# A change to a kernel

A Trainium2 kernel in raw Bass. Each change is traced through the code before it is run; then its result is given, and at the end why.

## The inputs

From the reference program:

~~~python
kernel_name = 'mk_conv_preact_d4_conv_nhwc256_r4_08f536'
~~~

The reference program's inputs, by name, type and shape:

~~~text
x: float32 [8, 16, 16, 64]
L0_conv_weight: float32 [144, 16, 16]
L0_conv_bias: float32 [16, 16]
L0_conv_gamma: float32 [16]
L0_conv_beta: float32 [16]
L0_conv_alpha: float32 [1]
L1_conv_Wq: float32 [64, 64]
L1_conv_Wk: float32 [64, 64]
L1_conv_Wv: float32 [64, 64]
L1_conv_w_lr: float32 [64]
L1_conv_w_forget: float32 [64]
L1_conv_w_eta: float32 [64]
L1_conv_w1_0: float32 [64, 128]
L1_conv_w2_0: float32 [128, 64]
L1_conv_w1_1: float32 [64, 128]
L1_conv_w2_1: float32 [128, 64]
L2_conv_W_qkv: float32 [192, 64]
L3_conv_in_w: float32 [64, 192]
L3_conv_in_b: float32 [192]
L3_conv_out_w: float32 [64, 64]
L3_conv_out_b: float32 [64]
L3_conv_gamma: float32 [64]
L3_conv_beta: float32 [64]
~~~

## The kernel

This version passes the check below. Parts that the changes do not touch are left out, as marked.

~~~python
from contextlib import ExitStack
import numpy as np
import concourse.bass as bass
from concourse import mybir
F32 = mybir.dt.float32
BF16 = mybir.dt.bfloat16
ALU = mybir.AluOpType
ACT = mybir.ActivationFunctionType
AX_X = mybir.AxisListType.X
B, H, W, C = 8, 16, 16, 64
BH, J = 2, 4
HW = H * W
POS = J * HW
NT = 2 * POS
P = 128
E1 = 128
NS = H
TOK = B * W
NK = 9
PADW = H + 6
NHD = 8
BANK = 512
GEPS = 1e-5
GC = 0.044715
GS = float(np.sqrt(2.0 / np.pi))
FILL = (1, 1, 1, 2)
POOL_SET = {"inv512": 1, "xpad": 2, "zero": 3, "bd": 10, "kv": 12, "scan": 16}
GRAD_SCALE = 2.0 / (W * C)
MAX_LR = 0.1
CONST_COLS = {}
# ... lines 31 to 37 stand in the diff
    return at
NCONST = _const_layout()
PARAM_COLS = {}
def _param_layout():
    at = 0
    for name, width in (("conv_bias", 2), ("conv_gamma", 2), ("conv_beta", 2), ("conv_alpha", 1), ("wk", P), ("wv", P),
# ... lines 44 to 50 left out
def conv_attn_scan_kernel(nc, xs_d, band_d, const_d, param_d, out_d):
    ctx = ExitStack()
    with ctx:
        def sb(name, shape):
            return ctx.enter_context(nc.sbuf_tensor(name, shape, F32))
        sems = {}
        def sem(name):
            if name not in sems:
                sems[name] = ctx.enter_context(nc.semaphore(name))
            return sems[name]
        ps = ctx.enter_context(nc.psum_tensor("ps", [P, 8, BANK], F32))
        psf = ps[:, :, :].rearrange("p b n -> p (b n)")
        const = sb("const_sb", [P, NCONST])
        param = sb("param_sb", [P, NPARAM])
        def cst(name, rows=P):
            a, b = CONST_COLS[name]
            return const[0:rows, a:b]
        def par(name):
            a, b = PARAM_COLS[name]
            return param[:, a:b]
        ident = cst("ident")
# ... lines 72 to 84 left out
        arena_att = sb("arena_att", [P, 2 * J * PADW * PADW + 2 * POS + NK * P + 2 * P])
        conv_cols, mem_cols, att_cols = carve(arena_conv), carve(arena_mem), carve(arena_att)
        xs = sb("xs_sb", [P, 2, BANK])
        sq = sb("sq", [P, 2, BANK])
# ... lines 89 to 100 left out
        xc = sb("xc", [P, POS])
        xn = sb("xn", [P, POS])
# ... lines 103 to 106 left out
        qraw = sb("qraw", [P, POS])
        nrm = sb("nrm", [P, POS])
        qt = sb("qt", [P, POS])
        kbd = sb("kbd", [P, NS * TOK])
# ... lines 111 to 142 left out
        k_inv = sb("k_inv", [P, 2 * J * BH])
        q_inv = sb("q_inv", [P, 2 * J * BH])
# ... lines 145 to 160 left out
        hf = sb("hf", [P, POS])
# ... lines 162 to 165 left out
        prod = att_cols(2, POS)
        mx = att_cols(P)
# ... lines 168 to 196 stand in the diff
            return buf_cols.rearrange("p (j g w) -> p j g w", j=J, g=BH)[64 * b2:64 * b2 + 64, :, b2, :]
        block = ctx.enter_context(nc.Block())
        @block.sync
        def _(sp):
# ... lines 201 to 204 left out
            for q in range(2):
                sp.wait_ge(sem("xo_ready"), q + 1)
                sp.dma_start(out_d[:, q, :, :], xo[:, q, :, :]).then_inc(sem("out_done"), 16)
            sp.wait_ge(sem("out_done"), 32)
        @block.gpsimd
        def _(pool):
            pool.memset(inv512[:, :], 1.0 / 512.0).then_inc(sem("pool_set"), 1)
            pool.memset(xpad[:, :, :, :], 0.0).then_inc(sem("pool_set"), 1)
            pool.memset(zero[:, :], 0.0).then_inc(sem("pool_set"), 1)
            pool.memset(kbd[:, :], 0.0).then_inc(sem("pool_set"), 1)
            pool.memset(vbd[:, :], 0.0).then_inc(sem("pool_set"), 1)
            pool.memset(h1bd[:, :], 0.0).then_inc(sem("pool_set"), 1)
            pool.memset(rbd[:, :], 0.0).then_inc(sem("pool_set"), 1)
            pool.memset(dhbd[:, :], 0.0).then_inc(sem("pool_set"), 1)
            pool.memset(r_fbd[:, :], 0.0).then_inc(sem("pool_set"), 1)
            pool.memset(u_tok[:, 1, :], 0.0).then_inc(sem("pool_set"), 1)
            pool.memset(kpad[:, :, :, :], 0.0).then_inc(sem("pool_set"), 1)
            pool.memset(vpad[:, :, :, :], 0.0).then_inc(sem("pool_set"), 1)
            pool.wait_ge(sem("q_inv"), 1)
# ... lines 224 to 227 left out
            with pool.Fori(0, NS) as t:
# ... lines 229 to 232 left out
                pool.tensor_tensor(spread_now[:, :], cst("block_j"), lrh[:, bass.ds(t, 1)].broadcast_to([P, J]),
                                   ALU.mult).then_inc(sem("keep_now"), 1)
# ... lines 235 to 239 left out
                def kept_part(m, new, done):
                    pool.wait_ge(sem(new), t + 1)
                    pool.tensor_tensor(qe[:, m, :].rearrange("p (b d) -> p b d", b=8),
                                       we[:, m, :].rearrange("p (b d) -> p b d", b=8),
                                       keep_now[:, 0:8].unsqueeze(2).broadcast_to([P, 8, C]),
                                       ALU.mult).then_inc(sem(done), 1)
# ... lines 246 to 252 left out
                pool.tensor_tensor(q10[:, :].rearrange("p (j e) -> p j e", j=J), w10[:, :].rearrange("p (j e) -> p j e", j=J),
                                   keep_now[:, 8:12].unsqueeze(2).broadcast_to([P, J, E1]),
                                   ALU.mult).then_inc(sem("q_10"), 1)
                pool.wait_ge(sem("h1_tok"), t + 1)
                pool.tensor_tensor(h1_fbd[:, :].rearrange("p (j n) -> p j n", j=J),
# ... lines 258 to 265 stand in the diff
            act.activation(sq[:, :, :], xs[:, :, :], ACT.Square).then_inc(sem("sq0"), 1)
            act.wait_ge(sem("const_in"), 16)
            act.wait_ge(sem("gvar0"), 1)
            act.activation(gst[:, 3, :], gst[:, 2, :], ACT.Sqrt, bias=cst("eps")).then_inc(sem("gstd0"), 1)
            act.wait_ge(sem("cvar"), 1)
            act.activation(csm[:, 2, :], csm[:, 1, :], ACT.Sqrt, bias=cst("eps")).then_inc(sem("cstd"), 1)
            act.wait_ge(sem("caff"), 1)
            for m in range(2):
                act.activation(relu_p[:, m, :], ps[:, m, :], ACT.Relu, bias=csm[:, 5, m:m + 1], scale=csm[:, 4, m:m + 1])
                act.activation(relu_n[:, m, :], ps[:, m, :], ACT.Relu, bias=csm[:, 7, m:m + 1],
                               scale=csm[:, 6, m:m + 1]).then_inc(sem("relu"), 1)
            act.wait_ge(sem("x1_tp"), 1)
            act.activation(xc[:, :], psf[:, 2 * BANK:4 * BANK], ACT.Copy).then_inc(sem("x1_ready"), 1)
            act.wait_ge(sem("nvar"), 1)
            act.activation(nsm[:, 2, :], nsm[:, 1, :], ACT.Sqrt, bias=cst("eps")).then_inc(sem("nstd"), 1)
# ... lines 281 to 297 stand in the diff
            for b2 in range(BH):
                act.activation(vbd[:, :].rearrange("p (t j g w) -> p g t j w", t=NS, j=J, g=BH)[64 * b2:64 * b2 + 64, b2],
                               psf[64 * b2:64 * b2 + 64, 4 * BANK:6 * BANK].rearrange("p (j t w) -> p t j w", j=J, t=NS),
                               ACT.Copy).then_inc(sem("v_ready"), 1)
            for half, bank in ((0, 6), (1, 4)):
                act.wait_ge(sem("ktok_tp"), half + 1)
                act.activation(ktok[:, half * POS:(half + 1) * POS], psf[:, bank * BANK:(bank + 2) * BANK], ACT.Copy)\
                   .then_inc(sem("ktok_ready"), 1)
            with act.Fori(0, NS) as t:
                def hidden(i, done, ready, kept):
                    act.wait_ge(sem(done), t + 1)
                    act.activation(act_u[:, i, :], ps[:, 4, P * i:P * i + P], ACT.Gelu_apprx_tanh).then_inc(sem(ready), 1)
                    act.activation(z_sq[:, i, :], ps[:, 4, P * i:P * i + P], ACT.Square)
                    act.activation(z_cp[:, i, :], ps[:, 4, P * i:P * i + P], ACT.Copy).then_inc(sem(kept), 1)
# ... lines 312 to 344 left out
            act.wait_ge(sem("nvar"), 2)
            act.activation(nsm[:, 2, :], nsm[:, 1, :], ACT.Sqrt, bias=cst("eps")).then_inc(sem("nstd"), 1)
            act.wait_ge(sem("aqkv_done"), 1)
            act.activation(aq[:, :], psf[:, 0:2 * BANK], ACT.Copy).then_inc(sem("aq_ready"), 1)
            act.wait_ge(sem("pool_set"), POOL_SET["kv"])
            act.wait_ge(sem("aqkv_done"), 3)
            act.activation(vpad[:, :, 3:3 + H, 3:3 + W], bhw(psf[:, 4 * BANK:6 * BANK], J), ACT.Copy).then_inc(sem("av_ready"), 1)
            act.wait_ge(sem("sub_ready"), 1)
            act.activation(att[:, :, :], att[:, :, :], ACT.Exp, scale=float((C // NHD) ** -0.5)).then_inc(sem("exp_done"), 1)
            act.wait_ge(sem("att_ready"), 1)
            for n in range(NK):
                if n >= 2:
                    act.wait_ge(sem("att_tp"), n - 1)
                act.activation(attx[n % 2][:, :].rearrange("p (h d) -> p h d", d=C // NHD),
                               att[:, n, :].unsqueeze(2).broadcast_to([P, P, C // NHD]), ACT.Copy).then_inc(sem("attx_ready"), 1)
# ... lines 360 to 391 stand in the diff
            def link(ins):
                linked[0] += 1
                ins.then_inc(sem("dve_link"), 1)
                dve.wait_ge(sem("dve_link"), linked[0])
# ... lines 396 to 404 left out
            dve.wait_ge(sem("pool_set"), POOL_SET["xpad"])
# ... lines 406 to 435 left out
            def group_norm(n):
# ... lines 437 to 439 left out
                for j in range(J):
                    last = dve.bn_aggr(nmv[:, j, :], nst[:, j, :])
# ... lines 442 to 448 left out
                dve.tensor_tensor(nsm[:, 1, :], nsm[:, 1, :], nsm[:, 3, :], ALU.subtract).then_inc(sem("nvar"), 1)
                dve.wait_ge(sem("nstd"), n + 1)
                link(dve.reciprocal(nsm[:, 5, :], nsm[:, 2, :]))
                for j in range(J):
                    dve.tensor_scalar(xn[:, j * HW:(j + 1) * HW], xc[:, j * HW:(j + 1) * HW], nsm[:, 0, j:j + 1],
                                      nsm[:, 5, j:j + 1], ALU.subtract, ALU.mult).then_inc(sem("xn_ready"), 1)
            dve.wait_ge(sem("x1_ready"), 1)
            group_norm(0)
            for m, new, buf in ((0, "w20_new", we), (1, "w11_new", we), (2, "q_21", qe)):
                dve.tensor_copy(buf[:, m, :].rearrange("p (b d) -> p b d", b=8),
                                par("mats_e")[:, m * C:(m + 1) * C].unsqueeze(1).broadcast_to([P, 8, C])).then_inc(sem(new), 1)
            dve.tensor_copy(w10[:, :].rearrange("p (j e) -> p j e", j=J), par("w1_0").unsqueeze(1).broadcast_to([P, J, E1]))\
               .then_inc(sem("w10_new"), 1)
            dve.wait_ge(sem("gate_sig"), 1)
# ... lines 463 to 469 stand in the diff
                            k_inv[:, :].unsqueeze(2).broadcast_to([P, 2 * J * BH, C])).then_inc(sem("k_spread"), 1)
            dve.wait_ge(sem("coef_ps"), 1)
            for i, buf in ((0, eta_e), (1, keep_e)):
                dve.tensor_copy(buf[:, :].rearrange("p (t j g) -> p g j t", t=NS, j=J),
                                ps[:, 7, 128 * i:128 * i + 128].rearrange("p (g j t) -> p g j t", g=BH, j=J))
            for i, buf in ((0, eta_d), (1, keep_d)):
                dve.tensor_copy(buf[:, :].rearrange("p (t j) -> p j t", t=NS),
                                ps[:, 7, 256 + 64 * i:320 + 64 * i].rearrange("p (j t) -> p j t", j=J))
            dve.tensor_copy(lrn[:, :], ps[:, 7, 384:384 + NS])
# ... lines 479 to 510 stand in the diff
                       .then_inc(sem(y), 1)
                def slope_1(i, t2):
                    dve.wait_ge(sem(t2), t + 1)
                    dve.scalar_tensor_tensor(z_s1[:, i, :], z_t2[:, i, :], -1.0, z_cp[:, i, :], ALU.add, ALU.mult).then_inc(sem("slope"), 1)
# ... lines 515 to 522 left out
                def by_pair(out, col, tp, done, scale):
                    dve.wait_ge(sem(tp), t + 1)
                    dve.scalar_tensor_tensor(out[:, :].rearrange("p (j n) -> p j n", j=J),
                                             ps[:, 7, col:col + P].unsqueeze(1).broadcast_to([P, J, P]), scale,
                                             cst("block_j").unsqueeze(2).broadcast_to([P, J, P]), ALU.mult, ALU.mult)\
                       .then_inc(sem(done), 1)
                def updated(m, grad, q, done):
                    dve.wait_ge(sem(grad), t + (1 if m < 3 else 2))
                    dve.wait_ge(sem(q), t + 1)
                    if m < 3:
# ... lines 533 to 539 stand in the diff
                    last = dve.tensor_tensor(halves(h1bd[:, :], b2), halves(ps[:, 5, 0:P], b2),
# ... lines 541 to 548 stand in the diff
                slope_3(0)
                dve.wait_ge(sem("h1mv"), t + 1)
                dve.wait_ge(sem("h2_ps"), t + 1)
                for b2 in range(BH):
                    last = dve.tensor_tensor(halves(rbd[:, :], b2), halves(ps[:, 5, P:2 * P], b2), halves(h1mv[:, :], b2), ALU.add)
                last.then_inc(sem("r_ready"), 1)
# ... lines 555 to 559 left out
                dve.scalar_tensor_tensor(dz[:, 1, :], z_g[:, 1, :], 1.0, ps[:, 4, 2 * P:3 * P], ALU.add, ALU.mult).then_inc(sem("dz1_ready"), 1)
                by_pair(r_fbd, 2 * P, "r_tp", "r_fbd", lrn[:, bass.ds(t, 1)])
                dve.wait_ge(sem("r_ready"), t + 1)
                dve.wait_ge(sem("dh1_ps"), t + 1)
                for b2 in range(BH):
# ... lines 565 to 571 stand in the diff
                updated(1, "g11", "q_11", "w11_new")
                updated(3, "g10", "q_10", "w10_new")
# ... lines 574 to 576 left out
            dve.tensor_tensor(we[:, 2, :], ps[:, 2, :], qe[:, 2, :], ALU.add).then_inc(sem("w21_new"), 1)
# ... lines 578 to 582 left out
            dve.tensor_scalar(wme[:, :, :], wms[:, :, :], 1.0 / B, None, ALU.mult).then_inc(sem("wm_sum"), 1)
            dve.wait_ge(sem("hf_done"), 1)
            link(dve.tensor_tensor(hf[:, :], psf[:, 4 * BANK:6 * BANK], qt[:, :], ALU.add))
            dve.tensor_tensor(xh[:, :], xc[:, :], hf[:, :], ALU.add).then_inc(sem("hf_ready"), 1)
            dve.wait_ge(sem("hf_ready"), 1)
# ... lines 588 to 598 stand in the diff
            for n in range(NK):
                if n >= 2:
                    dve.wait_ge(sem("score_done"), n - 1)
                dve.tensor_tensor(bhw(prod[:, n % 2, :], J), bhw(aq[:, :], J), shifted(kpad, n), ALU.mult).then_inc(sem("qk_ready"), 1)
            dve.wait_ge(sem("score_done"), NK)
            s_all = psf[:, 0:NK * P]
            link(dve.tensor_reduce(mx[:, :], s_all.rearrange("p (k n) -> p n k", k=NK), AX_X, ALU.max))
            dve.tensor_tensor(att[:, :, :], s_all.rearrange("p (k n) -> p k n", k=NK),
                              mx[:, :].unsqueeze(1).broadcast_to([P, NK, P]), ALU.subtract).then_inc(sem("sub_ready"), 1)
# ... lines 608 to 613 left out
            for n in range(NK):
                dve.wait_ge(sem("att_tp"), n + 1)
                if n >= 2:
                    dve.wait_ge(sem("av_done"), n - 1)
                a0 = (2 if n % 2 else 0) * BANK
                dve.tensor_tensor(bhw(prod[:, n % 2, :], J), bhw(psf[:, a0:a0 + 2 * BANK], J), shifted(vpad, n), ALU.mult)\
                   .then_inc(sem("pv_ready"), 1)
# ... lines 621 to 653 stand in the diff
            pe.wait_ge(sem("x_in"), 16)
# ... lines 655 to 657 left out
            for q in range(2):
                mm = pe.matmul(ps[:, 1, :], inv512[:, :], sq[:, q, :], start=(q == 0), stop=(q == 1))
            mm.then_inc(sem("gsum0"), 1)
            pe.wait_ge(sem("band_in"), 16)
            pe.wait_ge(sem("const_in"), 16)
            for m in range(2):
                for q in range(2):
                    pe.wait_ge(sem("xpad_ready"), q + 1)
                    for d in range(3):
                        mm = pe.matmul(ps[:, m, :], bandv[:, q, d, m, :], xpad[:, q, :, d:d + C],
# ... lines 668 to 674 left out
            for j in range(J):
                for q in range(2):
                    col = 2 * BANK + j * HW + q * P
                    mm = pe.transpose(psf[:, col:col + P], xs[:, q, j * P:(j + 1) * P], ident)
            mm.then_inc(sem("x1_tp"), 1)
            def keep_warm(bank, n):
                for _ in range(n):
                    pe.matmul(ps[:, bank, :], zero_bf[:, 0:P], zero_bf[:, :], start=True, stop=True)
            pe.wait_ge(sem("pool_set"), POOL_SET["zero"])
# ... lines 684 to 691 left out
            pe.wait_ge(sem("xn_ready"), J)
            def project(bank, w, src):
                for n in range(2):
                    mm = pe.matmul(ps[:, bank + n, :], w, src[:, n * BANK:(n + 1) * BANK], start=True, stop=True)
                return mm
# ... lines 697 to 704 stand in the diff
                                   cst("ones64")[:, 0:P:64], start=True, stop=True)
                return mm
            def turn_all(at, src):
# ... lines 708 to 715 stand in the diff
                    r = 3 * b2 + gate
                    pe.matmul(ps[:, 7, 128 * i + 64 * b2:128 * i + 64 * b2 + 64], const[0:6, r:r + 1].broadcast_to([6, P]),
                              vals[:, :], start=True, stop=True)
                pe.matmul(ps[:, 7, 256 + 64 * i:320 + 64 * i], cst("half_sel", 6)[:, i * P:(i + 1) * P], vals[:, :], start=True, stop=True)
            for j in range(J):
                mm = pe.matmul(ps[:, 7, 384:384 + NS], cst("tok_sel", 6)[:, j * P:(j + 1) * P], vals[:, j * NS:(j + 1) * NS],
                               start=(j == 0), stop=(j == J - 1))
# ... lines 723 to 732 stand in the diff
                for t in range(NS // 2):
                    mm = pe.transpose(psf[:, bank * BANK + t * P:bank * BANK + (t + 1) * P],
# ... lines 735 to 746 stand in the diff
                if m == 2:
# ... lines 748 to 751 left out
            pe.wait_ge(sem("pool_set"), POOL_SET["bd"])
            with pe.Fori(0, NS) as t:
                def per_pair(bank, col, w, x):
                    for j in range(J):
                        mm = pe.matmul(ps[:, bank, col + 32 * j:col + 32 * j + 32], w[:, P * j:P * j + P],
# ... lines 757 to 760 left out
                def turn_weights(bank, m):
                    for j in range(J):
                        mm = turn(bank, P * j, we[:, m, P * j:P * j + P])
                    return mm
                def gradient(m, left, right, half):
                    cols = slice(half * BANK // 2, (half + 1) * BANK // 2)
                    return pe.matmul(ps[:, m, cols], left, right[:, cols], start=False, stop=False, skip_group_check=True)
                pe.wait_ge(sem("w10_new"), t + 1)
                for j in range(J):
                    mm = pe.matmul(ps[:, 4, 32 * j:32 * j + 32], w10[:, P * j:P * j + P], kbd[:, bass.ds(t * P + 32 * j, 32)],
# ... lines 771 to 801 left out
                keep_warm(5, FILL[3])
                pe.wait_ge(sem("dz1_ready"), t + 1)
# ... lines 804 to 830 stand in the diff
            pe.matmul(ps[:, 2, BANK // 2:], u_tok[:, 1, :], r_fbd[:, BANK // 2:], start=False, stop=False,
                      skip_group_check=True).then_inc(sem("g21"), 1)
            pe.wait_ge(sem("wm_sum"), 1)
            pe.matmul(ps[:, 4, 0:E1], cst("dup64"), w10s[:, :], start=True, stop=True)
            pe.transpose(ps[:, 4, E1:2 * E1], w11s[:, :, :].rearrange("p g d -> p (g d)"), ident).then_inc(sem("wm_tp"), 1)
            pe.wait_ge(sem("wm_ready"), 1)
            def up(w, src, i):
                for n in range(4):
                    bh, half = n // 2, n % 2
# ... lines 840 to 843 left out
            def down(w, bank, i):
                for n in range(4):
                    bh, half = n // 2, n % 2
                    pe.wait_ge(sem("uf_ready"), 4 * i + n + 1)
                    mm = pe.matmul(ps[64 * bh:64 * bh + 64, bank + half, :], w, uf[:, n * BANK:(n + 1) * BANK], start=True, stop=True)
# ... lines 849 to 855 left out
            pe.wait_ge(sem("xn_ready"), 2 * J)
# ... lines 857 to 859 left out
            pe.wait_ge(sem("aq_ready"), 1)
            pe.wait_ge(sem("ak_ready"), 1)
            for n in range(NK):
                pe.wait_ge(sem("qk_ready"), n + 1)
                for i in range(8):
                    col = P * n + 16 * i
                    mm = pe.matmul(psf[:, col:col + 16], prod[:, n % 2, i * P:(i + 1) * P], cst("head_sel"), start=True, stop=True)
                mm.then_inc(sem("score_done"), 1)
            def turn_att(n):
# ... lines 869 to 872 left out
                for i in range(8):
                    mm = pe.transpose(psf[:, a0 + i * P:a0 + (i + 1) * P], attx[n % 2][:, i * P:(i + 1) * P], ident)
                mm.then_inc(sem("att_tp"), 1)
# ... lines 876 to 878 left out
            for n in range(NK):
                if n + 1 < NK:
                    turn_att(n + 1)
                pe.wait_ge(sem("pv_ready"), n + 1)
                for i in range(2):
# ... lines 884 to 916 stand in the diff
        a, b = CONST_COLS[name]
        v = np.asarray(value, np.float32).reshape(-1, b - a)
        c[:v.shape[0], a:b] = v
    i = np.arange(P)
    put("ident", np.eye(P))
    put("pair_half", 0.5 * (i[:, None] // 2 == i[None] // 2))
    put("sum16", (i[:, None] // 16 == i[None] // 16) / 16.0)
    put("ones64", i[:, None] // 64 == i[None] // 64)
# ... lines 925 to 931 stand in the diff
    for b2 in range(BH):
        half[3 * b2 + 2, 0, b2] = 1
        half[3 * b2 + 1, 1, b2] = 1
# ... lines 935 to 947 left out
def kernel(x, L0_conv_weight, L0_conv_bias, L0_conv_gamma, L0_conv_beta, L0_conv_alpha, L1_conv_Wq, L1_conv_Wk, L1_conv_Wv,
# ... lines 949 to 960 left out
    def put(name, value):
        a, b = PARAM_COLS[name]
        blk[:, a:b] = np.asarray(value).reshape(P, b - a)
    def rows16(v):
        return np.repeat(np.asarray(v).reshape(2, 8), 16, axis=1).T
# ... lines 966 to 997 left out
~~~

## The check

Each version is built for the chip and then run in the instruction-level simulator with its race detector on. The run must end, and the outputs must be finite and agree with the reference within bounds. A version can fail by a data race, a semaphore race, a deadlock, NaN or inf, wrong values, a read of memory that it has not written, or a refusal by the build. The simulator fills memory that was never written with NaN and refuses most reads of bytes that still belong to an earlier tile.

## Change 1, to the kernel above

~~~diff
--- before.py
+++ after.py
@@ -31,7 +31,7 @@
 def _const_layout():
     at = 0
     for name, width in (("ident", P), ("pair_half", P), ("sum16", P), ("ones64", P), ("dup64", P), ("head_sel", BH * NHD),
-                        ("center_d", C), ("block_j", J), ("half_sel", 2 * P), ("tok_sel", J * P), ("gate_scale", 2),
+                        ("center_neg", C), ("center_neg_t", P), ("block_j", J), ("half_sel", 2 * P), ("tok_sel", J * P), ("gate_scale", 2),
                         ("eps", 1)):
         CONST_COLS[name] = (at, at + width)
         at += width
@@ -168,29 +168,35 @@
         att = att_cols(NK, P)
         rs = att_cols(P)
         attx = (qraw, qt)
-        SW, SH = B * W, H * W
+        ROW = W * (H + 1)
         mem_again, att_again, conv_again = carve(arena_mem), carve(arena_att), carve(arena_conv)
-        in_w = sb("in_w", [P, SW * (H + 1)])
-        lam_w = mem_again(SW * (H + 1))
-        lam_h = mem_again(SH * (B + 1))
-        in_h = mem_again(SH * (B + 1))
-        fw = att_again(SW * (H + 1))
-        rw = att_again(SW * (H + 1))
-        fh = att_again(SH * (B + 1))
-        rh = conv_again(SH * (B + 1))
-        oml = kbd
+        lam = mem_again(B * ROW)
+        inp = mem_again(B * ROW)
+        sw = mem_again(B * ROW)
+        rw = att_again(B * ROW)
+        lam_b = att_again(HW * (B + 1))
+        inp_b = att_again(HW * (B + 1))
+        fb = conv_again(HW * (B + 1))
+        rb = sb("rb", [P, HW * (B + 1)])
+        tot = conv_again(NT)
+        xrow = mem_again(2, J, P)
         sig_i = vbd
         silu = ktok
         og = uf
-        nbias = sb("nbias", [P, 1])
-        tot = conv_again(NT)
-        yc = qraw
+        wout = sb("wout", [P, C])
+        cm = sb("cm", [P, 2 * C])
+        bout = sb("bout", [P, C])
         ysq = qt
+        yv = sb("yv", [P, 2 * B])
         xo = xh[:, :].rearrange("p (q j n) -> p q j n", q=2, j=J)
+        NWC = 4
         def seq_w(buf, lo, hi):
-            return buf[:, :].rearrange("p (b w s) -> p b s w", b=B, w=W)[:, lo:hi, 1:H + 1, :]
-        def seq_h(buf, lo, hi):
-            return buf[:, :].rearrange("p (h w s) -> p s h w", h=H, w=W)[:, 1 + lo:1 + hi, :, :]
+            return buf[:, :].rearrange("p (b w s) -> p b s w", w=W, s=H + 1)[:, lo:hi, 1:H + 1, :]
+        def seq_b(buf, n):
+            return buf[:, :].rearrange("p (w h s) -> p s h w", w=W, h=H)[:, 1 + 2 * n:3 + 2 * n]
+        def seqs_b(buf, wc):
+            n = W // NWC * H * (B + 1)
+            return buf[:, wc * n:(wc + 1) * n]
         def bhw(ap, n=B):
             return ap.rearrange("p (b h w) -> p b h w", b=n, h=H)
         def halves(buf_cols, b2):
@@ -258,8 +264,12 @@
                                    h1_tok[:, :].unsqueeze(1).broadcast_to([P, J, P]),
                                    spread_now[:, :].unsqueeze(2).broadcast_to([P, J, P]), ALU.mult).then_inc(sem("h1_fbd"), 1)
             pool.wait_ge(sem("hf_done"), 2)
-            for buf, n in ((lam_w, H), (in_w, H), (lam_h, B), (in_h, B)):
+            for buf, n in ((lam, H), (inp, H), (lam_b, B), (inp_b, B)):
                 pool.memset(buf[:, :].rearrange("p (n s) -> p n s", s=n + 1)[:, :, 0], 0.0).then_inc(sem("pool_set"), 1)
+            for n in range(4):
+                cols = slice(2 * n * ROW, 2 * (n + 1) * ROW)
+                pool.wait_ge(sem("scan_w"), n + 1)
+                pool.tensor_tensor(sw[:, cols], sw[:, cols], rw[:, cols], ALU.add).then_inc(sem("sw_ready"), 1)
         @block.scalar
         def _(act):
             act.wait_ge(sem("x_in"), 16)
@@ -281,17 +291,17 @@
             act.preload_act_table_set("gelu_apprx_tanh_and_others")
             act.wait_ge(sem("gate_done"), 1)
             act.activation(gates[:, :], psf[0:6, 0:POS], ACT.Tanh, scale=0.5).then_inc(sem("gate_sig"), 1)
-            act.wait_ge(sem("k_done"), 1)
-            act.activation(sq[:, :, :], ps[:, 2:4, :], ACT.Square).then_inc(sem("k_sq"), 1)
+            act.wait_ge(sem("kq_done"), 1)
+            act.activation(sq[:, :, :], ps[:, 2:4, :], ACT.Square).then_inc(sem("kq_sq"), 1)
             act.preload_act_table_set("sqrt_and_others")
             act.activation(kraw[:, :], psf[:, 2 * BANK:4 * BANK], ACT.Copy).then_inc(sem("kraw"), 1)
-            act.wait_ge(sem("k_sum"), 1)
-            act.activation(k_inv[:, :], ps[:, 6, 0:2 * J * BH], ACT.Sqrt).then_inc(sem("k_norm"), 1)
-            act.wait_ge(sem("q_done"), 1)
-            act.activation(sq[:, :, :], ps[:, 4:6, :], ACT.Square).then_inc(sem("q_sq"), 1)
+            act.wait_ge(sem("kq_sum"), 1)
+            act.activation(k_inv[:, :], ps[:, 6, 0:2 * J * BH], ACT.Sqrt).then_inc(sem("kq_norm"), 1)
+            act.wait_ge(sem("kq_done"), 2)
+            act.activation(sq[:, :, :], ps[:, 4:6, :], ACT.Square).then_inc(sem("kq_sq"), 1)
             act.activation(qraw[:, :], psf[:, 4 * BANK:6 * BANK], ACT.Copy).then_inc(sem("qraw"), 1)
-            act.wait_ge(sem("q_sum"), 1)
-            act.activation(q_inv[:, :], ps[:, 6, 2 * J * BH:4 * J * BH], ACT.Sqrt).then_inc(sem("q_norm"), 1)
+            act.wait_ge(sem("kq_sum"), 2)
+            act.activation(q_inv[:, :], ps[:, 6, 2 * J * BH:4 * J * BH], ACT.Sqrt).then_inc(sem("kq_norm"), 1)
             act.preload_act_table_set("gelu_apprx_tanh_and_others")
             act.wait_ge(sem("pool_set"), POOL_SET["bd"] - 2)
             act.wait_ge(sem("v_done"), 1)
@@ -360,32 +370,28 @@
             act.wait_ge(sem("nvar"), 3)
             act.activation(nsm[:, 2, :], nsm[:, 1, :], ACT.Sqrt, bias=cst("eps")).then_inc(sem("nstd"), 1)
             act.wait_ge(sem("pool_set"), POOL_SET["scan"])
-            act.wait_ge(sem("nbias_set"), 1)
             for n in range(4):
-                act.wait_ge(sem("feat_done"), n + 1)
-                act.activation(seq_w(lam_w, 2 * n, 2 * n + 2), bhw(ps[:, n, :], 2), ACT.Sigmoid, bias=par("scan_b")[:, 0:1])
-                act.activation(oml[:, n * BANK:(n + 1) * BANK], ps[:, n, :], ACT.Sigmoid, bias=nbias[:, :], scale=-1.0)\
+                act.wait_ge(sem("feat_done"), 2 * n + 1)
+                act.activation(seq_w(lam, 2 * n, 2 * n + 2), bhw(ps[:, n, :], 2), ACT.Sigmoid, bias=par("scan_b")[:, 0:1])\
                    .then_inc(sem("lam_ready"), 1)
-            for n in range(4):
-                act.wait_ge(sem("feat_done"), 4 + n + 1)
+                act.activation(seq_b(lam_b, n), bhw(ps[:, n, :], 2), ACT.Sigmoid, bias=par("scan_b")[:, 0:1])\
+                   .then_inc(sem("lam_b"), 1)
+                act.wait_ge(sem("feat_done"), 2 * n + 2)
                 act.activation(sig_i[:, n * BANK:(n + 1) * BANK], ps[:, 4 + n, :], ACT.Sigmoid, bias=par("scan_b")[:, 1:2])\
                    .then_inc(sem("sig_ready"), 1)
             for n in range(4):
                 act.wait_ge(sem("feat_done"), 8 + n + 1)
                 act.activation(og[:, n * BANK:(n + 1) * BANK], ps[:, n, :], ACT.Sigmoid, bias=par("scan_b")[:, 2:3])\
                    .then_inc(sem("og_ready"), 1)
-            act.activation(seq_h(lam_h, 0, B), seq_w(lam_w, 0, B), ACT.Copy).then_inc(sem("lam_h"), 1)
-            act.wait_ge(sem("in_w"), 4)
-            act.activation(seq_h(in_h, 0, B), seq_w(in_w, 0, B), ACT.Copy).then_inc(sem("in_h"), 1)
-            act.wait_ge(sem("yc_done"), 1)
-            act.activation(yc[:, :], psf[:, 0:2 * BANK], ACT.Copy)
-            act.activation(ysq[:, :], psf[:, 0:2 * BANK], ACT.Square).then_inc(sem("ysq"), 1)
-            act.wait_ge(sem("yvar_done"), 1)
-            act.activation(nrm[:, :], psf[:, 2 * BANK:4 * BANK], ACT.Sqrt, scale=1.0 / C, bias=cst("eps")).then_inc(sem("ystd"), 1)
-            for q in range(2):
-                act.wait_ge(sem("xo_tp"), q + 1)
-                act.activation(xo[:, q, :, :], ps[:, 6 + q, :].rearrange("p (j n) -> p j n", j=J), ACT.Copy)\
-                   .then_inc(sem("xo_ready"), 1)
+                act.wait_ge(sem("inp_ready"), n + 1)
+                act.activation(seq_b(inp_b, n), seq_w(inp, 2 * n, 2 * n + 2), ACT.Copy).then_inc(sem("inp_b"), 1)
+            act.preload_act_table_set("sqrt_and_others")
+            for n in range(4):
+                act.wait_ge(sem("out_mm"), n + 1)
+                act.activation(ysq[:, n * 4 * C:(n + 1) * 4 * C].rearrange("p (i c) -> p i c", c=C),
+                               ps[:, n, :].rearrange("p (i c) -> p i c", c=2 * C)[:, :, 0:C], ACT.Square).then_inc(sem("ysq"), 1)
+            act.wait_ge(sem("yvar"), 4)
+            act.activation(yv[:, :], yv[:, :], ACT.Sqrt, scale=1.0 / C, bias=cst("eps")).then_inc(sem("ystd"), 1)
         @block.vector
         def _(dve):
             linked = [0]
@@ -463,7 +469,7 @@
             link(dve.tensor_reduce(gsum[:, :], gates[:, :].rearrange("p (n w) -> p n w", w=W), AX_X, ALU.add))
             dve.tensor_scalar(vals[:, :], gsum[:, :], cst("gate_scale", 6)[:, 0:1], cst("gate_scale", 6)[:, 1:2], ALU.mult, ALU.add)\
                .then_inc(sem("vals"), 1)
-            dve.wait_ge(sem("k_norm"), 1)
+            dve.wait_ge(sem("kq_norm"), 1)
             link(dve.tensor_scalar(k_inv[:, :], k_inv[:, :], 1e-12, None, ALU.max))
             link(dve.reciprocal(k_inv[:, :], k_inv[:, :]))
             dve.tensor_copy(nrm[:, :].rearrange("p (n c) -> p n c", c=C),
@@ -479,32 +485,32 @@
             dve.tensor_scalar(lrh[:, :], ps[:, 7, 384:384 + NS], 0.5, None, ALU.mult).then_inc(sem("coef_ready"), 1)
             dve.wait_ge(sem("pool_set"), POOL_SET["bd"] - 2)
             dve.wait_ge(sem("kraw"), 1)
-            dve.wait_ge(sem("k_inv_tp"), 1)
+            dve.wait_ge(sem("inv_tp"), 1)
             for b2 in range(BH):
                 s = slice(64 * b2, 64 * b2 + 64)
                 last = dve.tensor_tensor(kbd[:, :].rearrange("p (t j g w) -> p g t j w", t=NS, j=J, g=BH)[s, b2],
                                          kraw[s, :].rearrange("p (j t w) -> p t j w", j=J, t=NS),
                                          psf[s, 0:2 * BANK].rearrange("p (j t w) -> p t j w", j=J, t=NS), ALU.mult)
             last.then_inc(sem("kbd_ready"), 1)
-            dve.wait_ge(sem("q_norm"), 1)
+            dve.wait_ge(sem("kq_norm"), 2)
             link(dve.tensor_scalar(q_inv[:, :], q_inv[:, :], 1e-12, None, ALU.max))
             dve.reciprocal(q_inv[:, :], q_inv[:, :]).then_inc(sem("q_inv"), 1)
             dve.wait_ge(sem("qraw"), 1)
-            dve.wait_ge(sem("q_inv_tp"), 1)
+            dve.wait_ge(sem("inv_tp"), 2)
             dve.tensor_tensor(qt[:, :], qraw[:, :], psf[:, 2 * BANK:4 * BANK], ALU.mult).then_inc(sem("qt_ready"), 1)
             dve.wait_ge(sem("m_zero"), 3)
             dve.wait_ge(sem("g10"), 1)
             dve.wait_ge(sem("coef_ready"), 1)
             with dve.Fori(0, NS) as t:
-                def mom_scale(m, done):
+                def mom_scale(m):
                     if m < 3:
                         v = ps[:, m, :].rearrange("p (b d) -> p b d", b=8)
                         dve.tensor_tensor(v, v, eta_e[:, bass.ts(t, 8)].unsqueeze(2).broadcast_to([P, 8, C]), ALU.mult)\
-                           .then_inc(sem(done), 1)
+                           .then_inc(sem("scaled"), 1)
                     else:
                         v = ps[:, 3, :].rearrange("p (j e) -> p j e", j=J)
                         dve.tensor_tensor(v, v, eta_d[:, bass.ts(t, J)].unsqueeze(2).broadcast_to([P, J, E1]), ALU.mult)\
-                           .then_inc(sem(done), 1)
+                           .then_inc(sem("scaled"), 1)
                 def arg(i, kept, y):
                     dve.wait_ge(sem(kept), t + 1)
                     dve.scalar_tensor_tensor(z_y[:, i, :], z_sq[:, i, :], 1.0 / GC, z_cp[:, i, :], ALU.add, ALU.mult)\
@@ -533,7 +539,7 @@
                         dve.tensor_tensor(we[:, m, :], ps[:, m, :], qe[:, m, :], ALU.add).then_inc(sem(done), 1)
                     else:
                         dve.tensor_tensor(w10[:, :], ps[:, 3, :], q10[:, :], ALU.add).then_inc(sem(done), 1)
-                mom_scale(1, "m11_scaled")
+                mom_scale(1)
                 updated(2, "g21", "q_21", "w21_new")
                 dve.wait_ge(sem("h1_ps"), t + 1)
                 for b2 in range(BH):
@@ -541,8 +547,8 @@
                                              halves(kbd[:, bass.ts(t, P)], b2), ALU.add)
                 last.then_inc(sem("h1_ready"), 1)
                 arg(0, "z0_kept", "y0")
-                mom_scale(0, "m20_scaled")
-                mom_scale(2, "m21_scaled")
+                mom_scale(0)
+                mom_scale(2)
                 slope_1(0, "t2_0")
                 arg(1, "z1_kept", "y1")
                 slope_2(0)
@@ -565,7 +571,7 @@
                     last = dve.scalar_tensor_tensor(halves(dhbd[:, :], b2), halves(ps[:, 5, 2 * P:3 * P], b2), 0.5,
                                                     halves(rbd[:, :], b2), ALU.mult, ALU.add)
                 last.then_inc(sem("dh1_ready"), 1)
-                mom_scale(3, "m10_scaled")
+                mom_scale(3)
                 dve.wait_ge(sem("du0_done"), t + 1)
                 dve.scalar_tensor_tensor(dz[:, 0, :], z_g[:, 0, :], 1.0, ps[:, 4, 3 * P:4 * P], ALU.add, ALU.mult).then_inc(sem("dz0_ready"), 1)
                 by_pair(dh_fbd, 3 * P, "dh1_tp", "dh_fbd", lrn[:, bass.ds(t, 1)])
@@ -588,11 +594,19 @@
             dve.wait_ge(sem("hf_done"), 2)
             link(dve.tensor_tensor(xc[:, :], psf[:, 6 * BANK:8 * BANK], xh[:, :], ALU.add))
             group_norm(1)
+            dve.tensor_scalar(wout[0:C, :], par("out_w")[0:C, 0:C], par("ln_gamma")[0:C], None, ALU.mult).then_inc(sem("wout"), 1)
             dve.wait_ge(sem("pool_set"), POOL_SET["kv"] - 1)
             dve.wait_ge(sem("aqkv_done"), 2)
             dve.tensor_copy(kpad[:, :, 3:3 + H, 3:3 + W], bhw(psf[:, 2 * BANK:4 * BANK], J)).then_inc(sem("ak_ready"), 1)
             dve.wait_ge(sem("ak_ready"), 1)
             dve.wait_ge(sem("aq_ready"), 1)
+            def gate_chunk(wc):
+                n = W // NWC
+                dve.wait_ge(sem("og_ready"), 4)
+                dve.wait_ge(sem("sum_done"), wc + 1)
+                dve.tensor_tensor(bhw(tot)[:, :, :, wc * n:(wc + 1) * n],
+                                  ps[:, 4 + wc, :].rearrange("p (b w h) -> p b h w", b=B, w=n),
+                                  bhw(og[:, :])[:, :, :, wc * n:(wc + 1) * n], ALU.mult).then_inc(sem("tot_ready"), 1)
             def shifted(buf, n):
                 dy, dx = 3 * (n // 3), 3 * (n % 3)
                 return buf[:, :, dy:dy + H, dx:dx + W]
@@ -621,33 +635,51 @@
             dve.wait_ge(sem("av_done"), NK)
             link(dve.tensor_tensor(xc[:, :], psf[:, 4 * BANK:6 * BANK], xc[:, :], ALU.add))
             group_norm(2)
-            dve.tensor_scalar(nbias[:, :], par("scan_b")[:, 0:1], -1.0, None, ALU.mult).then_inc(sem("nbias_set"), 1)
+            dve.wait_ge(sem("xrow_tp"), 1)
+            dve.tensor_copy(cm[:, 0:C], cst("center_neg"))
+            dve.tensor_copy(cm[:, C:2 * C], ps[:, 6, 0:C])
+            link(dve.tensor_copy(bout[:, :], ps[:, 6, C:2 * C]))
+            dve.tensor_tensor(xrow[:, :, :, :].rearrange("p q j (g c) -> p (q j g) c", c=C),
+                              psf[:, 4 * BANK:6 * BANK].rearrange("p (n c) -> p n c", c=C),
+                              bout[:, :].unsqueeze(1).broadcast_to([P, 16, C]), ALU.add).then_inc(sem("xrow_ready"), 1)
             for n in range(4):
                 cols = slice(n * BANK, (n + 1) * BANK)
+                rows = slice(2 * n * ROW, 2 * (n + 1) * ROW)
                 dve.wait_ge(sem("lam_ready"), n + 1)
                 dve.wait_ge(sem("sig_ready"), n + 1)
-                link(dve.scalar_tensor_tensor(silu[:, cols], ps[:, 4 + n, :], par("scan_b")[:, 1:2], sig_i[:, cols], ALU.add, ALU.mult))
-                dve.tensor_tensor(seq_w(in_w, 2 * n, 2 * n + 2), bhw(silu[:, cols], 2), bhw(oml[:, cols], 2), ALU.mult)\
-                   .then_inc(sem("in_w"), 1)
-            dve.wait_ge(sem("in_w"), 4)
-            dve.tensor_tensor_scan(fw[:, :], lam_w[:, :], in_w[:, :], 0.0, ALU.mult, ALU.add)
-            link(dve.tensor_tensor_scan(rw[:, ::-1], lam_w[:, ::-1], in_w[:, ::-1], 0.0, ALU.mult, ALU.add))
-            link(dve.tensor_tensor(fw[:, :], fw[:, :], rw[:, :], ALU.add))
-            dve.wait_ge(sem("lam_h"), 1)
-            dve.wait_ge(sem("in_h"), 1)
-            dve.tensor_tensor_scan(fh[:, :], lam_h[:, :], in_h[:, :], 0.0, ALU.mult, ALU.add)
-            link(dve.tensor_tensor_scan(rh[:, ::-1], lam_h[:, ::-1], in_h[:, ::-1], 0.0, ALU.mult, ALU.add))
-            link(dve.tensor_tensor(fh[:, :], fh[:, :], rh[:, :], ALU.add))
-            link(dve.tensor_tensor(bhw(tot[:, :]), seq_w(fw, 0, B), seq_h(fh, 0, B), ALU.add))
-            dve.wait_ge(sem("og_ready"), 4)
-            dve.tensor_tensor(tot[:, :], tot[:, :], og[:, :], ALU.mult).then_inc(sem("tot_ready"), 1)
+                dve.scalar_tensor_tensor(silu[:, cols], ps[:, 4 + n, :], par("scan_b")[:, 1:2], sig_i[:, cols], ALU.add, ALU.mult)\
+                   .then_inc(sem("silu"), 1)
+                dve.wait_ge(sem("silu"), n + 1)
+                for b in (2 * n, 2 * n + 1):
+                    last = dve.scalar_tensor_tensor(seq_w(inp, b, b + 1)[:, 0], seq_w(lam, b, b + 1)[:, 0], -1.0,
+                                                    bhw(silu)[:, b], ALU.add, ALU.mult)
+                last.then_inc(sem("inp_ready"), 1)
+                dve.wait_ge(sem("inp_ready"), n + 1)
+                dve.tensor_tensor_scan(sw[:, rows], lam[:, rows], inp[:, rows], 0.0, ALU.mult, ALU.add)
+                dve.tensor_tensor_scan(rw[:, rows][:, ::-1], lam[:, rows][:, ::-1], inp[:, rows][:, ::-1], 0.0, ALU.mult, ALU.add)\
+                   .then_inc(sem("scan_w"), 1)
+            dve.wait_ge(sem("lam_b"), 4)
+            dve.wait_ge(sem("inp_b"), 4)
+            for wc in range(NWC):
+                f, r, la, x = (seqs_b(buf, wc) for buf in (fb, rb, lam_b, inp_b))
+                dve.tensor_tensor_scan(f, la, x, 0.0, ALU.mult, ALU.add).then_inc(sem("scan_b"), 1)
+                dve.tensor_tensor_scan(r[:, ::-1], la[:, ::-1], x[:, ::-1], 0.0, ALU.mult, ALU.add).then_inc(sem("scan_b"), 1)
+                if wc:
+                    gate_chunk(wc - 1)
+            gate_chunk(NWC - 1)
+            for n in range(4):
+                dve.wait_ge(sem("ysq"), n + 1)
+                dve.tensor_reduce(yv[:, 4 * n:4 * n + 4], ysq[:, n * 4 * C:(n + 1) * 4 * C].rearrange("p (i c) -> p i c", c=C), AX_X,
+                                  ALU.add).then_inc(sem("yvar"), 1)
             dve.wait_ge(sem("ystd"), 1)
-            link(dve.reciprocal(nrm[:, :], nrm[:, :]))
-            link(dve.tensor_tensor(yc[:, :], yc[:, :], nrm[:, :], ALU.mult))
-            dve.tensor_scalar(yc[:, :], yc[:, :], par("ln_gamma"), par("ln_beta"), ALU.mult, ALU.add).then_inc(sem("yn_ready"), 1)
-            dve.wait_ge(sem("proj_done"), 1)
-            dve.scalar_tensor_tensor(xc[:, :], psf[:, 4 * BANK:6 * BANK], par("out_b"), xc[:, :], ALU.add, ALU.add)\
-               .then_inc(sem("x4_ready"), 1)
+            link(dve.reciprocal(yv[:, :], yv[:, :]))
+            for q in range(2):
+                for b in range(B):
+                    col = (2 * b + q) * 2 * C + C
+                    g, j = b // J, b % J
+                    last = dve.scalar_tensor_tensor(xo[:, q, j, g * C:(g + 1) * C], psf[:, col:col + C], yv[:, 2 * b + q:2 * b + q + 1],
+                                                    xrow[:, q, j, g * C:(g + 1) * C], ALU.mult, ALU.add)
+                last.then_inc(sem("xo_ready"), 1)
         @block.tensor
         def _(pe):
             pe.wait_ge(sem("pool_set"), POOL_SET["inv512"])
@@ -697,8 +729,8 @@
             for n in range(2):
                 mm = pe.matmul(ps[0:6, n, :], par("gates"), xn[:, n * BANK:(n + 1) * BANK], start=True, stop=True)
             mm.then_inc(sem("gate_done"), 1)
-            project(2, par("wk"), xn).then_inc(sem("k_done"), 1)
-            project(4, par("wq"), xn).then_inc(sem("q_done"), 1)
+            project(2, par("wk"), xn).then_inc(sem("kq_done"), 1)
+            project(4, par("wq"), xn).then_inc(sem("kq_done"), 1)
             def square_sums(col):
                 for i in range(2 * J):
                     mm = pe.matmul(ps[:, 6, col + BH * i:col + BH * i + BH], sq[:, i // J, (i % J) * P:(i % J + 1) * P],
@@ -708,8 +740,8 @@
                 for i in range(2 * J):
                     mm = pe.transpose(psf[:, at * BANK + i * P:at * BANK + (i + 1) * P], src[:, i * P:(i + 1) * P], ident)
                 return mm
-            pe.wait_ge(sem("k_sq"), 1)
-            square_sums(0).then_inc(sem("k_sum"), 1)
+            pe.wait_ge(sem("kq_sq"), 1)
+            square_sums(0).then_inc(sem("kq_sum"), 1)
             pe.wait_ge(sem("vals"), 1)
             for i, gate in ((0, 2), (1, 1)):
                 for b2 in range(BH):
@@ -723,10 +755,10 @@
             mm.then_inc(sem("coef_ps"), 1)
             pe.wait_ge(sem("gate_sig"), 1)
             pe.wait_ge(sem("k_spread"), 1)
-            turn_all(0, nrm).then_inc(sem("k_inv_tp"), 1)
-            pe.wait_ge(sem("q_sq"), 1)
-            pe.wait_ge(sem("k_norm"), 1)
-            square_sums(2 * J * BH).then_inc(sem("q_sum"), 1)
+            turn_all(0, nrm).then_inc(sem("inv_tp"), 1)
+            pe.wait_ge(sem("kq_sq"), 2)
+            pe.wait_ge(sem("kq_norm"), 1)
+            square_sums(2 * J * BH).then_inc(sem("kq_sum"), 1)
             pe.wait_ge(sem("qraw"), 1)
             project(4, par("wv"), xn).then_inc(sem("v_done"), 1)
             def turn_keys(bank, half):
@@ -735,12 +767,12 @@
                                       kbd[:, half * POS + t * P:half * POS + (t + 1) * P], ident)
                 mm.then_inc(sem("ktok_tp"), 1)
             pe.wait_ge(sem("kbd_ready"), 1)
-            pe.wait_ge(sem("q_norm"), 1)
+            pe.wait_ge(sem("kq_norm"), 2)
             pe.wait_ge(sem("coef_ready"), 1)
             turn_keys(6, 0)
             pe.wait_ge(sem("kraw"), 1)
             pe.wait_ge(sem("q_spread"), 1)
-            turn_all(2, hf).then_inc(sem("q_inv_tp"), 1)
+            turn_all(2, hf).then_inc(sem("inv_tp"), 1)
             pe.wait_ge(sem("v_ready"), 2)
             turn_keys(4, 1)
             for m in range(4):
@@ -804,27 +836,27 @@
                 per_pair(5, 2 * P, we[:, 1, :], dz[:, 1, :]).then_inc(sem("dh1_ps"), 1)
                 pe.wait_ge(sem("w20_d"), t + 1)
                 turn(6, 2 * P, dz[:, 1, :]).then_inc(sem("dz1_tp"), 1)
-                pe.wait_ge(sem("m21_scaled"), t + 1)
+                pe.wait_ge(sem("scaled"), 4 * t + 3)
                 pe.wait_ge(sem("r_fbd"), t + 1)
                 gradient(2, u_tok[:, 1, :], r_fbd, 0)
                 pe.wait_ge(sem("dh1_ready"), t + 1)
                 per_pair(4, 3 * P, wd[:, 0, :], dhbd).then_inc(sem("du0_done"), 1)
                 turn(7, 3 * P, dhbd[:, :]).then_inc(sem("dh1_tp"), 1)
                 pe.wait_ge(sem("dz1_tok"), t + 1)
-                pe.wait_ge(sem("m11_scaled"), t + 1)
+                pe.wait_ge(sem("scaled"), 4 * t + 1)
                 pe.wait_ge(sem("h1_fbd"), t + 1)
                 gradient(1, dz_tok[:, 1, :], h1_fbd, 0)
                 pe.wait_ge(sem("dz0_ready"), t + 1)
                 turn(6, 3 * P, dz[:, 0, :]).then_inc(sem("dz0_tp"), 1)
                 gradient(1, dz_tok[:, 1, :], h1_fbd, 1).then_inc(sem("g11"), 1)
-                pe.wait_ge(sem("m10_scaled"), t + 1)
+                pe.wait_ge(sem("scaled"), 4 * t + 4)
                 pe.wait_ge(sem("k_fbd"), t + 1)
                 pe.wait_ge(sem("dz0_tok"), t + 1)
                 for j in range(J):
                     mm = pe.matmul(ps[:, 3, P * j:P * j + P], k_fbd[:, P * j:P * j + P], dz_tok[:, 0, :], start=False, stop=False,
                                    skip_group_check=True)
                 mm.then_inc(sem("g10"), 1)
-                pe.wait_ge(sem("m20_scaled"), t + 1)
+                pe.wait_ge(sem("scaled"), 4 * t + 2)
                 pe.wait_ge(sem("dh_fbd"), t + 1)
                 gradient(0, u_tok[:, 0, :], dh_fbd, 0)
                 gradient(0, u_tok[:, 0, :], dh_fbd, 1).then_inc(sem("g20"), 1)
@@ -884,33 +916,47 @@
                     mm = pe.matmul(ps[:, 4 + i, :], ident, prod[:, n % 2, i * BANK:(i + 1) * BANK], start=(n == 0), stop=(n == NK - 1))
                 mm.then_inc(sem("av_done"), 1)
             norm_group(2)
-            pe.wait_ge(sem("xn_ready"), 3 * J)
-            for f in range(3):
-                for n in range(4):
-                    bh, half = n // 2, n % 2
-                    bank = (4 if f == 1 else 0) + n
-                    if f == 1 and n == 3:
-                        pe.wait_ge(sem("nvar"), 3)
-                    if f == 2:
-                        pe.wait_ge(sem("lam_ready"), n + 1)
-                    pe.matmul(ps[:, bank, :], par("scan_w")[64 * bh:64 * bh + 64, f * P:(f + 1) * P],
-                              xn[64 * bh:64 * bh + 64, half * BANK:(half + 1) * BANK], start=True, stop=True).then_inc(sem("feat_done"), 1)
-            pe.wait_ge(sem("tot_ready"), 1)
-            for n in range(4):
-                bh, half = n // 2, n % 2
-                mm = pe.matmul(ps[64 * bh:64 * bh + 64, half, :], cst("center_d"), tot[:, n * BANK:(n + 1) * BANK], start=True, stop=True)
-            mm.then_inc(sem("yc_done"), 1)
-            pe.wait_ge(sem("ysq"), 1)
-            for n in range(2):
-                mm = pe.matmul(ps[:, 2 + n, :], cst("ones64"), ysq[:, n * BANK:(n + 1) * BANK], start=True, stop=True)
-            mm.then_inc(sem("yvar_done"), 1)
-            pe.wait_ge(sem("yn_ready"), 1)
-            project(4, par("out_w"), yc).then_inc(sem("proj_done"), 1)
-            pe.wait_ge(sem("x4_ready"), 1)
             for q in range(2):
                 for j in range(J):
-                    mm = pe.transpose(ps[:, 6 + q, j * P:(j + 1) * P], xc[:, j * HW + q * P:j * HW + (q + 1) * P], ident)
-                mm.then_inc(sem("xo_tp"), 1)
+                    col = 4 * BANK + (q * J + j) * P
+                    pe.transpose(psf[:, col:col + P], xc[:, j * HW + q * P:j * HW + (q + 1) * P], ident)
+            pe.wait_ge(sem("wout"), 1)
+            pe.matmul(ps[:, 6, 0:C], cst("center_neg_t", C), wout[0:C, :], start=True, stop=True)
+            pe.matmul(ps[:, 6, C:2 * C], par("ln_beta")[0:C].broadcast_to([C, P]), par("out_w")[0:C, 0:C], start=True, stop=False)
+            pe.matmul(ps[:, 6, C:2 * C], par("out_b")[0:C].broadcast_to([C, P]), cst("ident", C)[:, 0:C], start=False, stop=True)\
+              .then_inc(sem("xrow_tp"), 1)
+            keep_warm(0, 7)
+            pe.wait_ge(sem("xn_ready"), 3 * J)
+            def feature(f, n, bank):
+                bh, half = n // 2, n % 2
+                pe.matmul(ps[:, bank, :], par("scan_w")[64 * bh:64 * bh + 64, f * P:(f + 1) * P],
+                          xn[64 * bh:64 * bh + 64, half * BANK:(half + 1) * BANK], start=True, stop=True).then_inc(sem("feat_done"), 1)
+            for n in range(4):
+                feature(0, n, n)
+                if n == 0:
+                    pe.wait_ge(sem("xrow_ready"), 1)
+                feature(1, n, 4 + n)
+            for n in range(4):
+                pe.wait_ge(sem("lam_b"), n + 1)
+                feature(2, n, n)
+            pe.wait_ge(sem("sw_ready"), 4)
+            pe.wait_ge(sem("silu"), 4)
+            for wc in range(NWC):
+                n = W // NWC
+                pe.matmul(ps[:, 4 + wc, :], ident,
+                          sw[:, :].rearrange("p (b w s) -> p b w s", b=B, w=W)[:, :, wc * n:(wc + 1) * n, 1:], start=True, stop=False)
+            for wc in range(NWC):
+                for i, buf in enumerate((fb, rb)):
+                    pe.wait_ge(sem("scan_b"), 2 * wc + i + 1)
+                    mm = pe.matmul(ps[:, 4 + wc, :], ident, seqs_b(buf, wc).rearrange("p (n s) -> p s n", s=B + 1)[:, 1:, :],
+                                   start=False, stop=(i == 1))
+                mm.then_inc(sem("sum_done"), 1)
+            pe.wait_ge(sem("og_ready"), 4)
+            pe.wait_ge(sem("tot_ready"), NWC)
+            for n in range(4):
+                for i in range(4 * n, 4 * n + 4):
+                    mm = pe.matmul(psf[:, i * P:(i + 1) * P], tot[:, i * P:(i + 1) * P], cm[:, :], start=True, stop=True)
+                mm.then_inc(sem("out_mm"), 1)
 def _constants():
     c = np.zeros((P, NCONST), np.float32)
     def put(name, value):
@@ -925,7 +971,9 @@
     put("dup64", i[:, None] % 64 == i[None] % 64)
     put("head_sel", i[:, None] // 8 == np.arange(BH * NHD)[None])
     ch = 2 * (i // 4) + i % 2
-    put("center_d", (ch[:, None] == np.arange(C)[None]) - 1.0 / C)
+    center_neg = 1.0 / C - (ch[:, None] == np.arange(C)[None])
+    put("center_neg", center_neg)
+    put("center_neg_t", center_neg.T)
     put("block_j", i[:, None] // 32 == np.arange(J)[None])
     half = np.zeros((6, 2, BH, 64), np.float32)
     tok = np.zeros((6, J, J, BH, W), np.float32)
~~~

### Trace

1. Hunks in order.
 - Constants: `center_d` becomes `center_neg` (64 columns) plus `center_neg_t` (128).
 - Buffers: `lam`, `inp`, `sw`, `xrow` go in `arena_mem`; `rw`, `lam_b`, `inp_b` in `arena_att`; `fb`, `tot` in `arena_conv`. New tensors are `rb`, `wout`, `cm`, `bout`, `yv`; `in_w` and `nbias` go.
 - Pool: the four late memsets name new buffers, and a loop of adds into `sw` follows.
 - ACT: k/q semaphores merge into `kq_*`, and the scan-phase copies and output tail are rewritten.
 - DVE: the `kq_norm` and `inv_tp` waits, the `scaled` semaphore in `mom_scale`, `wout`, `gate_chunk`, the chunked scans and the output tail.
 - PE: `kq_*`, `inv_tp`, the `scaled` waits and the new feature/sum/output tail in banks 0 to 7.
 - `_constants`: two new puts.

2. Constants. `center_neg.T` is 64 by 128, reshaped to width 128, so it fills 64 rows. The reader is `cst("center_neg_t", C)`, rows 0 to 63. The other reader, `tensor_copy(cm[:, 0:C], cst("center_neg"))`, has 128 rows. Both agree.

3. Merged k/q semaphores. Can a wait for q be met by another increment? `kq_done` is raised by PE at `project(2, ...)` and then at `project(4, ...)`; ACT waits 1, then 2. The Trainium skill's TensorE page states that matmuls complete in program order. `kq_sq` and `kq_norm` come only from ACT, whose queue is strict FIFO; `kq_sum` and `inv_tp` only from PE. Values 1 and 2 therefore identify k and q.

4. `scaled`. DVE order in one trip is `mom_scale(1)`, `(0)`, `(2)`, `(3)`.
 At t=0 the values are 1, 2, 3, 4; at t=8 they are 33 to 36; at t=15, 61 to 64.
 PE waits `4 * t + 3` for m=2, `+ 1` for m=1, `+ 4` for m=3 and `+ 2` for m=0. Each matches its moment bank. In trip t the PE's wait for 4t+3 precedes `gradient(2, u_tok[:, 1, :], r_fbd, 0)`, as the wait on `m21_scaled` did, and each count stands for the same `mom_scale` call as the old semaphore, so the merge adds no cycle.

5. Sizes. ROW = 16*17 = 272, so B*ROW = 2176; HW*(B+1) = 256*9 = 2304.
 `arena_att` holds 2*4*22*22 + 2048 + 1152 + 256 = 7328 columns. The new carve takes 2176 + 2304 + 2304 = 6784, which fits.
 `arena_conv` takes 2304 + 2048 as before. `arena_mem` now needs 3*2176 + 1024 = 7552 against 6784 before; its size is in left-out lines, so nothing is concluded. SBUF growth outside the arenas is about 2 KiB.

6. Who owns the bytes of `arena_att` when its second carve is written? The printed `att_cols` calls give `prod` (2048), `mx` (128), `att` (1152) and `rs` (128), a total of 3456. The remaining 3872 is exactly two padded [P, 4, 22, 22] buffers, `kpad` and `vpad`. The whole arena therefore belongs to attention.
 With the pads first, `kpad` is 0 to 1935, `vpad` 1936 to 3871, `prod` 3872 to 5919, `mx` 5920 to 6047 and `att` 6048 to 7199. The second carve puts `rw` at 0 to 2175, `lam_b` at 2176 to 4479 and `inp_b` at 4480 to 6783. Since the first carve fills all 7328 columns, another carve order would also leave these two over attention buffers.

7. When are `lam_b` and `inp_b` first written? Pool has `pool.wait_ge(sem("hf_done"), 2)` and then `for buf, n in ((lam, H), (inp, H), (lam_b, B), (inp_b, B))` with `pool.memset(...)[:, :, 0], 0.0`.
 For `lam_b` the stride is 9, so columns 2176, 2185, 2194 and on to 4471 are zeroed. For `inp_b` they are 4480, 4489 and on to 6775. Before the change, the third and fourth buffers of this loop were `lam_h` and `in_h` in `arena_mem`, and `in_w` had its own tensor; none touched `arena_att`.

8. Is the end of attention ordered before these memsets? DVE waits for the same `hf_done` of 2 before `link(dve.tensor_tensor(xc...))`, `group_norm(1)` and the `kpad` copy. So `hf_done` 2 comes before attention starts, and Pool has no wait on `av_done`, `score_done` or `nvar` in between.
 The other direction is equally open. ACT writes `vpad[:, :, 3:3 + H, 3:3 + W]` after `pool_set` at `POOL_SET["kv"]` = 12, which the early pad memsets satisfy. DVE writes `prod[:, n % 2, :]` after waits on `score_done`. Only `POOL_SET["scan"]` = 16 covers the late memsets, and ACT waits for it after `nvar` 3, once attention is over.

9. A concrete pair: column 3877 = 2176 + 9*189 is zeroed by Pool through `lam_b`. DVE writes it as element 5 of `prod` at n=0, and PE reads it as `prod[:, n % 2, ...]`. No semaphore connects Pool's third late memset to that write or read. Column 6055 = 4480 + 9*175 lies in `att`, written by DVE and ACT, with the same gap. These are unordered accesses to the same SBUF bytes.

10. Could timing make it harmless? If Pool runs early, attention overwrites some zeros: `lam_b` at column 3877 keeps a product in slot s=0. `seq_b` writes only slots 1 to 8, so the scan would read that leftover instead of the reset. If Pool runs late, it clears live attention data. Both orders damage values, but the missing order is met first, during attention.

11. Remaining places, briefly. Pool's `sw` adds wait for `scan_w` n+1, raised by the reverse scan, which follows the forward scan on DVE's FIFO. `feature(2, n, n)` waits for `lam_b` n+1, after both ACT readers of bank n. `gate_chunk` waits for `sum_done` wc+1. The output matmuls wait for `tot_ready` 4, after banks 4 to 7 have been read. These close.

12. The merges and the sum chain look sound. The retargeted Pool memsets reach into bytes attention is still to use, with nothing ordering them on any schedule. The race detector should report this before the final values are compared; wrong values would be the secondary effect.

Verdict before the run: it fails with a data race (chance of passing: 4 in 100).

### Result

The version failed with a data race.

~~~text
RaceCondition: Single-core race (core 0)
WRITE(arena_att) without proper synchronization with prior op WRITE(arena_att) which is Pool instruction #196, but this WRITE is only synchronized with Pool instructions through #193.
Prior Instruction I-138 :  PL Memset out=[dt.float32@arena_att_set+2176:[[7328, 128], [9, 256]]] mode=Const constant=0  update:S[pool_set]++1
Current Instruction I-603 : DVE TensorTensor wait:S[aq_ready]>=1 out=[dt.float32@arena_att_set+3872:[[7328, 128], [1, 1024]]] in=[dt.float32@kraw_set:[[1024, 128], [1, 1024]], dt.float32@arena_att_set:[[7328, 128], [484, 4], [22, 16], [1, 16]]] op=AluOpType.mult  update:S[qk_ready]++1
~~~

## Trying a fix

Steps 8 and 9 found this: I-138 is Pool's `lam_b` memset (`arena_att` 2176, step 9), and I-603 is DVE's first `prod` write at 3872, ordered only behind Pool #193, not #196. `lam_b` and `inp_b` memsets need ordering after attention's last accesses, which `av_done` at `NK` marks.

~~~diff
--- before.py
+++ after.py
@@ -265,4 +265,5 @@
                                    spread_now[:, :].unsqueeze(2).broadcast_to([P, J, P]), ALU.mult).then_inc(sem("h1_fbd"), 1)
             pool.wait_ge(sem("hf_done"), 2)
+            pool.wait_ge(sem("av_done"), NK)
             for buf, n in ((lam, H), (inp, H), (lam_b, B), (inp_b, B)):
                 pool.memset(buf[:, :].rearrange("p (n s) -> p n s", s=n + 1)[:, :, 0], 0.0).then_inc(sem("pool_set"), 1)
~~~

PE raises `av_done` to 9 after the last `prod` read, itself behind DVE's `vpad` and `prod` work, so all four late memsets follow attention. Attention needs at most count 12 of `pool_set`, and ACT asks for 16 only after `nvar` 3, so no cycle forms. The likely remaining risk is a fault in the rewritten tail or in the `arena_mem` layout, which rests on left-out lines. Chance of passing: 85 in 100.

The patched version passed the check.

The pass confirms that waiting for `av_done` at `NK` closes the race reported on `lam_b` and the same gap on `inp_b` (not run on a chip). The patch cures the fault but orders more than needed: the `lam` and `inp` memsets, in `arena_mem`, are held too, giving up their possible overlap with attention, and Pool's `hf_done` wait becomes redundant. No other printed place needs mending. The rewritten tail passed only as a whole.

## Why change 1 failed

The deciding rule is in the Trainium skill's overview: engines run in parallel and only semaphores order them. Before the change, the second carve of `arena_att` held only `fw`, `rw` and `fh`, which DVE itself wrote after its wait on `av_done`; of Pool's memsets only the early ones of the pads reached the arena, and attention waits for those through `pool_set`. A chip would be harmed (not run): a memset before attention's writes loses slot-0 resets, and one during attention can zero live data.

The trace in hindsight. Steps 7 to 9 decided it. Step 6 assumed that the pads come first, because the first `arena_att` carves are left out; the message settles this with an input at the arena's start and the DVE write right behind the two pads.

Step 8 is false in one clause: "DVE writes `prod[:, n % 2, :]` after waits on `score_done`". That wait stands under `if n >= 2`, so the first two trips, the reported one included, have none. The finding is unaffected. Step 10 goes too far in "Both orders damage values": a memset that happened to run after attention's last access, and before ACT and DVE use the buffer, would do no harm, but in change 1 nothing enforces that order.

Step 5 left the size of `arena_mem` open; the patched version carves it alike and passed. The `inp_b` overlap in step 9 is the same fault, and the added wait covers it.

To carry over. When a scratch buffer moves into a reused arena, check that its earliest writer, often a preparatory memset on another engine, is ordered after the last access, read or write, to the previous contents of the same bytes, and not merely after an event that precedes that phase.
